# A change to a kernel

A Trainium2 kernel in Tile for eight cores. Each change is traced through the code before it is run; then its result is given, and at the end why.

## The inputs

From the reference program:

~~~python
kernel_name = 'mk_adj_resnorm_d2_adj_1024_38a92d'
def setup_float32(seed: int = 0):
    np.random.seed(seed)
    _w = jnp.asarray
    def _rec_inputs():
        import jax
        import jax.numpy as jnp
        _gk = jax.random.key(0)
        x = -0.0003929 + 0.9999 * jax.random.normal(jax.random.fold_in(_gk, 1), (32, 512, 1024), jnp.float32)
        _w = (1.0 + jnp.arange(512, dtype=jnp.float32)) ** -0.5
        _w = _w / _w.mean()
        _pij = jnp.clip(0.0625 * _w[:, None] * _w[None, :], 0.0, 1.0)
        _a = jax.random.uniform(jax.random.fold_in(_gk, 2), (512, 512)) < _pij
        _a = jnp.logical_or(_a, jnp.swapaxes(_a, -1, -2))
        _a = jnp.logical_or(_a, jnp.eye(512, dtype=bool))
        _af = _a.astype(jnp.float32)
        _af = _af * jax.random.uniform(jax.random.fold_in(_gk, 3), (512, 512), jnp.float32, 0.05, 0.198159)
        adj = _af
        return x, adj
    x, adj = _rec_inputs()
    def _L0_gnn_setup():
        import jax, jax.numpy as jnp
        import numpy as np
        NEG_SLOPE = 0.01
        key = jax.random.key(0)
        k1, k2, k3, k4, k5 = jax.random.split(key, 5)
        B, C, N, O = (32, 512, 1024, 512)
        x = jax.random.normal(k1, (B, C, N), dtype=jnp.float32)
        wq = jax.random.normal(k2, (C,), dtype=jnp.float32) * (1.0 / np.sqrt(C))
        wk = jax.random.normal(k3, (C,), dtype=jnp.float32) * (1.0 / np.sqrt(C))
        wm = jax.random.normal(k4, (O, C), dtype=jnp.float32) * (1.0 / np.sqrt(C))
        bm = jax.random.normal(k5, (O,), dtype=jnp.float32) * 0.01
        return {'x': x, 'wq': wq, 'wk': wk, 'wm': wm, 'bm': bm}
    _L0_gnn_all = _L0_gnn_setup()
    _L0_gnn_in = {k: v for k, v in _L0_gnn_all.items() if k in ('wq', 'wk', 'bm', )}
    del _L0_gnn_all
    def _L1_gnn_setup():
        import jax, jax.numpy as jnp
        import numpy as np
        DIM = 199
        K_HOP = 3
        def _khop_support(n, k):
            A = np.eye(n, dtype=np.float64)
            idx = np.arange(n)
            A[idx, (idx + 1) % n] = 1.0
            A[(idx + 1) % n, idx] = 1.0
            S = np.linalg.matrix_power(A, k)
            return (S > 0).astype(np.float32)
        key = jax.random.key(0)
        kx, kk = jax.random.split(key)
        batch, n, f = (256, DIM, 1024)
        x = jax.random.normal(kx, (batch, n, f), dtype=jnp.float32)
        support = jnp.asarray(_khop_support(n, K_HOP))
        limit = float(np.sqrt(6.0 / (n + n)))
        kernel = jax.random.uniform(kk, (n, n), minval=-limit, maxval=limit, dtype=jnp.float32)
        bias = jnp.zeros((f,), dtype=jnp.float32)
        return {'x': x, 'support': support, 'kernel': kernel, 'bias': bias}
    _L1_gnn_all = _L1_gnn_setup()
    _L1_gnn_in = {k: v for k, v in _L1_gnn_all.items() if k in ('bias', )}
    del _L1_gnn_all
    return {
        "x": x,
        "adj": adj,
        "L0_gnn_wq": _L0_gnn_in["wq"],
        "L0_gnn_wk": _L0_gnn_in["wk"],
        "L0_gnn_bm": _L0_gnn_in["bm"],
        "L1_gnn_bias": _L1_gnn_in["bias"],
    }
def setup_inputs():
    return {k: jnp.asarray(v).astype(jnp.bfloat16) for k, v in setup_float32(0).items()}
~~~

## The kernel

This version passes the check below.

~~~python
import contextlib
import concourse.bass as bass
import concourse.tile as tile
from concourse import mybir
from concourse.libnrt import (
    PhysicalAddress,
    get_dma_mask_from_physical,
    logical_to_physical_core_id,
)
from concourse.masks import make_identity
BF = mybir.dt.bfloat16
F32 = mybir.dt.float32
ALU = mybir.AluOpType
ACTF = mybir.ActivationFunctionType
AX = mybir.AxisListType
ET = mybir.EngineType
P = 128
NB = 4
C = 512
N = 1024
CT = C // P
NT = N // P
S = 6
H = 2
W = 1024 // H
EPS = 1e-5
SLOPE = 0.01
ORDER = """
Y0.5 q1 r0 m1 Y0.6 Y0.7 Y1.7 Y1.6 Y1.1 Y1.3 Y1.5 Y1.0 Y1.2 W0 d0 r1
B0.0 i0 a0 A0.1 A0.2 A0.3 q2 d1 m2 Y1.4 Y2.6 i1 Y2.3 r2 A1.0 A1.1
A1.2 A1.3 Y2.0 q3 d2 Y2.7 Y2.1 Y2.2 O0.0 m3 Y3.1 O0.1 Y3.0 i2 r3 O0.2
Y3.4 O0.3 Y2.4 Y3.6 O1.0 Y2.5 Y3.5 A2.0 O1.1 Y3.2 O1.2 d3 O1.3 A2.1 Y3.7 Y3.3
A2.2 A2.3 i3 A3.0 O2.0 O2.1 A3.1 O2.2 A3.2 O2.3 A3.3 O3.012 O3.3
"""
W_ACT = [(), (0, 3, 6), (5, 6), (1, 2, 3, 4)]
SLACK = [[14.0, 14.0, 9.0, 0.0], [8.0, 9.0, 5.0, 10.0], [5.0, 2.0, 9.0, 9.0], [0.0, 8.0, 7.0, 14.0]]
U = 0.2632
LAT = 0.16
class Op:
    __slots__ = ("eng", "dur", "fn", "deps", "users", "slack", "deadline", "start", "end", "left", "lag")
    def __init__(self, eng, dur, fn, slack, at, lag):
        self.lag = lag
        self.eng, self.dur, self.fn, self.slack = eng, dur, fn, slack
        self.deps, self.users = set(), set()
        self.start, self.end = at, None if at is None else at + dur
class Plan:
    def __init__(self):
        self.ops, self.writers, self.readers, self.turn = [], {}, {}, {}
    def current(self, key):
        if "#" not in key:
            return key
        slot, rest = key.split("#")
        turn, dot, part = rest.partition(".")
        assert self.turn[slot] == int(turn), f"{slot} was taken again before its last use"
        return slot + dot + part
    def op(self, eng, dur, fn, r=(), w=(), slack=None, at=None, lag=0.0):
        o = Op(eng, dur, fn, slack, at, lag)
        r, w = [self.current(key) for key in r], [self.current(key) for key in w]
        for key in r:
            o.deps |= self.writers[key]
        for key in w:
            o.deps |= self.readers.get(key, set()) | self.writers.get(key, set())
        for key in r:
            self.readers.setdefault(key, set()).add(o)
        for key in w:
            self.writers[key], self.readers[key] = {o}, set()
        o.deps.discard(o)
        for d in o.deps:
            d.users.add(o)
        self.ops.append(o)
    def order(self):
        clock = 0.0
        planned = {}
        for o in self.ops:
            if o.eng == "PE":
                clock = max([clock] + [d.end for d in o.deps if d.eng == "IN"])
                planned[o] = clock
                clock += o.dur
        for o in reversed(self.ops):
            own = planned.get(o, 1e9)
            if o.slack is not None:
                last = max([planned[d] for d in self._before(o) if d in planned], default=0.0)
                own = min(own, last + o.slack)
            o.deadline = min([own] + [u.deadline - o.dur - o.lag - LAT for u in o.users])
        free = {"PE": 0.0, "ACT": 0.0, "DVE": 0.0, "POOL": 0.0}
        pe = [o for o in self.ops if o.eng == "PE"]
        for o in self.ops:
            o.left = sum(1 for d in o.deps if d.eng != "IN")
        ready = {e: [o for o in self.ops if o.eng == e and not o.left] for e in free}
        done = []
        pe_next = 0
        def ready_at(o):
            return max([0.0] + [d.end + d.lag + (LAT if d.eng != o.eng else 0.0 if d.eng == "PE" else 0.06) for d in o.deps])
        total = sum(1 for o in self.ops if o.eng != "IN")
        while len(done) < total:
            best = None
            for e in free:
                if e == "PE":
                    if pe_next >= len(pe) or pe[pe_next].left:
                        continue
                    o = pe[pe_next]
                    t = max(free[e], ready_at(o))
                else:
                    if not ready[e]:
                        continue
                    times = [(max(free[e], ready_at(o)), o) for o in ready[e]]
                    tmin = min(t for t, _ in times)
                    t, o = min(((t, o) for t, o in times if t <= tmin + 0.1), key=lambda p: p[1].deadline)
                if best is None or t < best[0]:
                    best = (t, e, o)
            t, e, o = best
            o.start, o.end = t, t + o.dur
            free[e] = o.end
            if e == "PE":
                pe_next += 1
            else:
                ready[e].remove(o)
            for u in o.users:
                u.left -= 1
                if not u.left and u.eng in ready:
                    ready[u.eng].append(u)
            done.append(o)
        self.free = free
        return sorted(done, key=lambda o: o.start)
    def _before(self, o):
        seen, todo = set(), list(o.deps)
        while todo:
            d = todo.pop()
            if d not in seen and d.eng != "IN":
                seen.add(d)
                if d.eng != "PE":
                    todo.extend(d.deps)
        return seen
def input_shard_spec():
    return {"x": (("core_a", "core_b", "hbm"), None, None)}
def kernel(tc, ins, outs):
    nc = tc.nc
    x, adj = ins["x"], ins["adj"]
    wq, wk, bm, bias = ins["L0_gnn_wq"], ins["L0_gnn_wk"], ins["L0_gnn_bm"], ins["L1_gnn_bias"]
    out = outs[0]
    with (
        tc.tile_pool(name="const", bufs=1) as const,
        tc.tile_pool(name="xp", bufs=1) as xp,
        tc.tile_pool(name="wk", bufs=1) as wp,
        tc.tile_pool(name="ps", bufs=1, space=bass.MemoryType.PSUM) as pp,
        tc.tile_pool(name="rx", bufs=1) as rx,
        contextlib.ExitStack() as stack,
    ):
        slots = [rx.tile([P, 7, W], BF, name=f"slot{i}") for i in range(S)]
        cc = stack.enter_context(
            tc.collective(replica_groups=[list(range(8))], shared_outs=[t[:] for t in slots], sems=2 * S + 1)
        )
        arrived, freed, told = cc.sems[:S], cc.sems[S:2 * S], cc.sems[2 * S]
        xs = [xp.tile([P, CT, N], BF, name=f"x{b}") for b in range(NB)]
        adj_sb = const.tile([P, CT, C], BF, name="adj_sb")
        rows = const.tile([12, P], BF, name="rows")
        bias_bf = const.tile([P, N], BF, name="bias_bf")
        for h in range(2):
            nc.sync.dma_start(out=adj_sb[:, 2 * h:2 * h + 2, :],
                              in_=adj[h * 256:(h + 1) * 256, :].rearrange("(t p) m -> p t m", p=P))
        nc.scalar.dma_start(out=rows[0:4, :], in_=wq[:].rearrange("(t p) -> t p", p=P))
        nc.scalar.dma_start(out=rows[4:8, :], in_=wk[:].rearrange("(t p) -> t p", p=P))
        for h in range(2):
            cols = slice(h * 512, (h + 1) * 512)
            nc.sync.dma_start(out=xs[0][:, :, cols], in_=x[0].rearrange("(t p) n -> p t n", p=P)[:, :, cols])
        nc.scalar.dma_start(out=rows[8:12, :], in_=bm[:].rearrange("(t p) -> t p", p=P))
        for b in range(1, NB):
            nc.sync.dma_start(out=xs[b][:], in_=x[b].rearrange("(t p) n -> p t n", p=P))
        nc.sync.dma_start(out=bias_bf[:], in_=bias[:].partition_broadcast(P))
        nc.scalar.preload_act_table_set("natural_log_exp_and_others")
        ident = const.tile([P, P], BF, name="ident")
        make_identity(nc, ident[:])
        warm = const.tile([P, 512], BF, name="warm")
        epst = const.tile([P, 1], F32, name="epst")
        ones32 = const.tile([P, P], BF, name="ones32")
        wqk = const.tile([P, CT, 2], BF, name="wqk")
        wmT = const.tile([P, CT, C], BF, name="wmT")
        nbm = const.tile([P, CT], F32, name="nbm")
        w2 = const.tile([P, CT, C], BF, name="w2")
        def ring(pool, n, shape, dt, name):
            return [pool.tile(shape, dt, name=f"{name}{i}") for i in range(n)]
        bigs = ring(pp, 3, [P, N], F32, "big")
        smls = ring(pp, 2, [P, C], F32, "sml")
        ys = ring(wp, 2, [P, NT, C], BF, "y")
        wts = ring(wp, 2, [P, NT, N], BF, "wt")
        ABs = ring(wp, 2, [P, 2, N], BF, "AB")
        dbs = ring(wp, 1, [P, N], BF, "db")
        dis = ring(wp, 2, [P, N], F32, "di")
        ts_ = ring(wp, 2, [P, N], F32, "tmp")
        zs = ring(wp, 3, [P, N], BF, "z")
        us = ring(wp, 3, [P, N], BF, "u")
        junks = ring(wp, 2, [P, N], BF, "junk")
        x1s = ring(wp, 2, [P, CT, N], BF, "x1")
        qks = ring(wp, 2, [P, NT, 2], F32, "qk")
        qms = ring(wp, 2, [P, 1], BF, "qm")
        qmaxs = ring(wp, 2, [P, 1], F32, "qmax")
        ss = ring(wp, 2, [P, NT], F32, "s")
        tps = ring(wp, 2, [P, 2, NT], F32, "tp")
        acs = ring(wp, 2, [P, NT], F32, "ac")
        bcs = ring(wp, 2, [P, NT], F32, "bc")
        abs_ = ring(wp, 2, [P, 2, NT], BF, "ab")
        bcbs = ring(wp, 2, [P, NT], BF, "bcb")
        r16s = ring(wp, 2, [16, P], BF, "r16")
        scr = [nc.dram_tensor(f"scr{i}", [16, P], BF) for i in range(2)]
        R = 6
        sums, nms, sqs, rss = (ring(wp, R, [P, w], F32, n) for n, w in (("sum", 2), ("nm", 1), ("sq", 1), ("rs", 1)))
        plan = Plan()
        op = plan.op
        count = {"big": 0, "sml": 0, "ln": 0, "tmp": 0, "z": 0, "u": 0}
        def take(kind, n):
            i = count[kind] % n
            count[kind] += 1
            return i
        def big():
            i = take("big", 3)
            plan.turn[f"big{i}"] = count["big"]
            return bigs[i], f"big{i}#{count['big']}"
        def sml():
            i = take("sml", 2)
            plan.turn[f"sml{i}"] = count["sml"]
            return smls[i], f"sml{i}#{count['sml']}"
        op("IN", 0, None, w=["rows"], at=11.9)
        op("IN", 0, None, w=["rows2"], at=16.5)
        op("IN", 0, None, w=["ident"], at=10.5)
        op("IN", 0, None, w=["adj0"], at=11.4)
        op("IN", 0, None, w=["adj1"], at=12.2)
        op("IN", 0, None, w=["x0.0"], at=13.8)
        op("IN", 0, None, w=["x0.1"], at=15.4)
        for b in range(1, NB):
            op("IN", 0, None, w=[f"x{b}.0", f"x{b}.1"], at=16.0 + 3.2 * b)
        op("IN", 0, None, w=["bias"], at=27.0)
        xk = [f"x{b}.{h}" for b in range(NB) for h in range(2)]
        op("DVE", 8.9, None, w=["start"])
        op("ACT", 8.9, None, w=["start_a"])
        op("PE", 8.9, None, w=["start_p"])
        op("DVE", 0.3, lambda: nc.vector.memset(warm[:], 0.0), r=["start"], w=["warm"])
        op("DVE", 0.1, lambda: nc.vector.memset(epst[:], EPS), r=["start"], w=["eps"])
        op("DVE", 0.1, lambda: nc.vector.memset(ones32[:], 1.0 / 32.0), r=["start"], w=["ones"])
        pw, kw = big()
        def warm_mm():
            for i in range(5):
                nc.tensor.matmul(pw[:, (i % 2) * 512:(i % 2 + 1) * 512], lhsT=warm[:, 0:P], rhs=warm[:],
                                 start=True, stop=True)
        op("PE", 2.15, warm_mm, r=["warm"], w=[kw])
        def bf(t, n):
            return t[:].bitcast(BF)[:, 0:n]
        pts = [big() for _ in range(2)]
        def tr(h):
            for t in range(CT):
                for o in (2 * h, 2 * h + 1):
                    c0 = (t % 2) * C + o * P
                    nc.tensor.transpose(bf(pts[t // 2][0], N)[:, c0:c0 + P], adj_sb[:, o, t * P:(t + 1) * P], ident[:])
        def tr_op(h):
            op("PE", 0.86, lambda: tr(h), r=[f"adj{h}", "ident"], w=[pts[0][1], pts[1][1]])
        tr_op(0)
        vt, kv = sml()
        op("PE", 0.1, lambda: nc.tensor.transpose(bf(vt, 8), rows[0:8, :], ident[0:8, 0:8]),
           r=["rows", "ident"], w=[kv])
        op("DVE", 0.1, lambda: nc.vector.tensor_copy(wqk[:].rearrange("p t j -> p j t"),
                                                     bf(vt, 8).rearrange("p (j t) -> p j t", j=2)),
           r=[kv], w=["wqk"])
        tr_op(1)
        for t in range(CT):
            dst, src = wmT[:, t, :], bf(pts[t // 2][0], N)[:, (t % 2) * C:(t % 2 + 1) * C]
            if t % 2:
                op("ACT", 0.5, lambda dst=dst, src=src: nc.scalar.copy(dst, src), r=[pts[t // 2][1]], w=[f"wmT{t}"])
            else:
                op("DVE", 0.4, lambda dst=dst, src=src: nc.vector.tensor_copy(dst, src),
                   r=[pts[t // 2][1]], w=[f"wmT{t}"])
        def late_weights(b):
            vb, kb = sml()
            op("PE", 0.1, lambda: nc.tensor.transpose(bf(vb, 12), rows[:], ident[0:12, 0:12]),
               r=["rows", "rows2", "ident"], w=[kb])
            op("DVE", 0.1, lambda: nc.vector.tensor_scalar(nbm[:], bf(vb, 12)[:, 8:12], -1.0, None, ALU.mult),
               r=[kb], w=["nbm"])
            for t in range(CT):
                def sq(t=t):
                    nc.vector.tensor_tensor(w2[:, t, :], adj_sb[:, t, :], adj_sb[:, t, :], ALU.mult)
                    blk = w2[:, t, t * P:(t + 1) * P]
                    nc.vector.tensor_tensor(blk, blk, ident[:], ALU.add)
                op("DVE", 0.55, sq, r=["adj0", "adj1", "ident", "wmT0", "wmT2"], w=[f"w2.{t}"])
        late = []
        def y_stage(b, js, wide=False):
            if wide:
                bt, kb = big()
            for i, j in enumerate(js):
                if wide:
                    py, kp = bt[:, i * C:(i + 1) * C], kb
                else:
                    tl, kp = sml()
                    py = tl[:]
                def mm(py=py, j=j):
                    for t in range(CT):
                        nc.tensor.matmul(py, lhsT=xs[b][:, t, j * P:(j + 1) * P], rhs=wmT[:, t, :],
                                         start=(t == 0), stop=(t == CT - 1))
                kps = f"{kp}.{i}" if wide else kp
                op("PE", CT * U - 0.01, mm, r=[f"x{b}.{j // 4}", "wmT0", "wmT1", "wmT2", "wmT3"], w=[kp, kps] if wide and i == 0 else [kps])
                late.append((b, j, py, [kp, kps] if wide else [kp]))
        def y_evac():
            for b, j, py, kr in late:
                def evac(b=b, j=j, py=py):
                    nc.scalar.activation(ys[b % 2][:, j, :], py, ACTF.Copy, scale=bcs[b % 2][:, j:j + 1])
                op("ACT", 0.58, evac, r=kr + [f"bc{b % 2}"], w=[f"y{b % 2}.{j}"])
            late.clear()
        def Y(b, js):
            for j in js:
                y_stage(b, [j])
                y_evac()
        def qk_mm(b, between=lambda: None):
            i = b % 2
            tl, kp = sml()
            pq = tl[:, 0:2 * NT].rearrange("p (j c) -> p j c", c=2)
            def mm(js):
                for j in js:
                    for t in range(CT):
                        nc.tensor.matmul(pq[:, j, :], lhsT=xs[b][:, t, j * P:(j + 1) * P], rhs=wqk[:, t, :],
                                         start=(t == 0), stop=(t == CT - 1))
            op("PE", 0.39, lambda: mm(range(4)), r=["wqk", f"x{b}.0"], w=[kp])
            between()
            op("PE", 0.39, lambda: mm(range(4, 8)), r=["wqk", f"x{b}.1"], w=[kp])
            op("DVE", 0.1, lambda: nc.vector.tensor_copy(qks[i][:], pq), r=[kp], w=[f"qk{i}"])
            op("DVE", 0.1, lambda: nc.vector.reduce_max(qms[i][:], qks[i][:, :, 0], AX.X),
               r=[f"qk{i}"], w=[f"qm{i}"])
        def qk_max(b):
            i = b % 2
            q, k = qks[i][:, :, 0], qks[i][:, :, 1]
            pm, kp = sml()
            op("PE", 0.08, lambda: nc.tensor.matmul(pm[:, 0:P], lhsT=qms[i][:, 0:1].to_broadcast([P, P]),
                                                    rhs=ident[:], start=True, stop=True), r=[f"qm{i}", "ident"], w=[kp])
            op("DVE", 0.22, lambda: nc.vector.reduce_max(qmaxs[i][:], pm[:, 0:P], AX.X), r=[kp], w=[f"qx{i}"])
            qx = qmaxs[i][:, 0:1]
            def shift():
                nc.vector.tensor_scalar(ss[i][:], q, qx, None, ALU.subtract)
                nc.vector.tensor_scalar(tps[i][:, 0, :], k, qx, 0.0, ALU.add, ALU.min)
                nc.vector.tensor_scalar(tps[i][:, 1, :], k, qx, 0.0, ALU.add, ALU.max)
            op("DVE", 0.4, shift, r=[f"qk{i}", f"qx{i}"], w=[f"st{i}"])
            def expo():
                nc.scalar.activation(bcs[i][:], ss[i][:], ACTF.Exp, scale=SLOPE)
                nc.scalar.activation(abs_[i][:, 0, :], tps[i][:, 0, :], ACTF.Exp, scale=1.0 - SLOPE)
                nc.scalar.activation(abs_[i][:, 1, :], tps[i][:, 1, :], ACTF.Exp, scale=-(1.0 - SLOPE))
                nc.scalar.activation(acs[i][:], ss[i][:], ACTF.Exp, scale=1.0 - SLOPE)
            op("ACT", 0.5, expo, r=[f"st{i}"], w=[f"bc{i}", f"ab{i}", f"ac{i}"])
            op("DVE", 0.08, lambda: nc.vector.tensor_copy(bcbs[i][:], bcs[i][:]), r=[f"bc{i}"], w=[f"bcb{i}"])
        def ab_rows_mm(b):
            i = b % 2
            for h in range(2):
                pb, kp = big()
                def mm(pb=pb, h=h):
                    for j in range(NT):
                        nc.tensor.matmul(pb[:, j * P:(j + 1) * P], rhs=ident[:],
                                         lhsT=abs_[i][:, h, j:j + 1].to_broadcast([P, P]), start=True, stop=True)
                op("PE", 0.53, mm, r=[f"ab{i}", "ident"], w=[kp])
                op("ACT", 0.92, lambda pb=pb, h=h: nc.scalar.copy(ABs[i][:, h, :], pb[:]), r=[kp], w=[f"AB{i}.{h}"])
        def ab_rows(b):
            if b == 0:
                return ab_rows_mm(b)
            i = b % 2
            tl, kp = sml()
            op("PE", 0.12, lambda: nc.tensor.transpose(bf(tl, N)[0:16, 0:P], abs_[i][:].rearrange("p h j -> p (h j)"),
                                                       ident[:]), r=[f"ab{i}", "ident"], w=[kp])
            op("DVE", 0.1, lambda: nc.vector.tensor_copy(r16s[i][:], bf(tl, N)[0:16, 0:P]), r=[kp], w=[f"r16{i}"])
            op("ACT", 0.1, lambda: nc.scalar.dma_start(out=scr[i][:], in_=r16s[i][:]), r=[f"r16{i}"], w=[f"scr{i}"],
               lag=2.6)
            op("ACT", 0.1, lambda: nc.scalar.dma_start(
                out=ABs[i][:].rearrange("p h n -> p (h n)"),
                in_=scr[i][:].rearrange("a n -> (a n)").partition_broadcast(P)),
               r=[f"scr{i}"], w=[f"AB{i}.0", f"AB{i}.1"], lag=4.5)
        def w_stage(b):
            i = b % 2
            for j in range(NT):
                wj = wts[i][:, j, :]
                if j in W_ACT[b]:
                    op("ACT", 0.97, lambda j=j, wj=wj: nc.scalar.activation(
                        wj, ABs[i][:, 0, :], ACTF.Copy, scale=acs[i][:, j:j + 1]),
                       r=[f"AB{i}.0", f"ac{i}"], w=[f"w{i}.{j}"])
                else:
                    op("DVE", 0.4, lambda j=j, wj=wj: nc.vector.tensor_scalar(
                        wj, ABs[i][:, 0, :], acs[i][:, j:j + 1], None, ALU.mult),
                       r=[f"AB{i}.0", f"ac{i}"], w=[f"w{i}.{j}"])
                op("DVE", 0.6, lambda wj=wj: nc.vector.tensor_tensor(wj, wj, ABs[i][:, 1, :], ALU.max),
                   r=[f"AB{i}.1"], w=[f"w{i}.{j}"])
        def d_sum(b):
            i = b % 2
            pd, kp = big()
            def mm():
                for h in range(2):
                    for j in range(NT):
                        g = 32 * (j % 4)
                        nc.tensor.matmul(pd[g:g + 32, h * 512:(h + 1) * 512],
                                         lhsT=bcbs[i][:, j:j + 1].to_broadcast([P, 32]),
                                         rhs=wts[i][:, j, h * 512:(h + 1) * 512], start=(j < 4), stop=(j >= 4),
                                         tile_position=(0, g))
            op("PE", 1.5, mm, r=[f"bcb{i}"] + [f"w{i}.{j}" for j in range(NT)], w=[kp])
            op("ACT", 0.9, lambda: nc.scalar.copy(dbs[0][:], pd[:]), r=[kp], w=["db"])
        def d_inv(b):
            i = b % 2
            pe, kp = big()
            def mm():
                for h in range(2):
                    nc.tensor.matmul(pe[:, h * 512:(h + 1) * 512], lhsT=ones32[:],
                                     rhs=dbs[0][:, h * 512:(h + 1) * 512], start=True, stop=True)
            op("PE", 2 * U, mm, r=["db", "ones"], w=[kp])
            op("ACT", 0.92, lambda: nc.scalar.activation(dis[i][:], pe[:], ACTF.Ln), r=[kp], w=[f"di{i}"])
            op("ACT", 0.95, lambda: nc.scalar.activation(dis[i][:], dis[i][:], ACTF.Exp, scale=-1.0), w=[f"di{i}"])
        def ln_tail(src, ks, i, halves, dst, kd, slack=None):
            jk = i % 2
            if halves:
                op("DVE", 0.08, lambda: nc.vector.tensor_scalar(nms[i][:], sums[i][:, 0:1], sums[i][:, 1:2], -1.0 / N,
                                                                ALU.add, ALU.mult),
                   r=[f"sum{i}.0", f"sum{i}.1"], w=[f"nm{i}"])
            else:
                op("DVE", 0.08, lambda: nc.vector.tensor_scalar(nms[i][:], sums[i][:, 0:1], -1.0 / N, None, ALU.mult),
                   r=[f"sum{i}.0"], w=[f"nm{i}"])
            op("ACT", 1.14, lambda: nc.scalar.activation(junks[jk][:], src, ACTF.Square, bias=nms[i][:, 0:1],
                                                         accum_out=sqs[i][:]),
               r=[f"nm{i}"] + ks, w=[f"sq{i}", f"junk{jk}"])
            def rstd():
                nc.scalar.activation(rss[i][:], sqs[i][:], ACTF.Ln, scale=1.0 / N, bias=epst[:, 0:1])
                nc.scalar.activation(rss[i][:], rss[i][:], ACTF.Exp, scale=-0.5)
            op("ACT", 0.3, rstd, r=[f"sq{i}", "eps"], w=[f"rs{i}"])
            op("DVE", 0.4, lambda: nc.vector.tensor_scalar(dst, src, nms[i][:, 0:1], rss[i][:, 0:1],
                                                           ALU.add, ALU.mult),
               r=[f"nm{i}", f"rs{i}"] + ks, w=kd, slack=slack)
        def A(b, ts, halves=False):
            i = b % 2
            pas = {t: big() for t in ts}
            def mm(j, hs):
                for t in ts:
                    for h in hs:
                        nc.tensor.matmul(pas[t][0][:, h * 512:(h + 1) * 512], lhsT=ys[i][:, j, t * P:(t + 1) * P],
                                         rhs=wts[i][:, j, h * 512:(h + 1) * 512], start=(j == 0), stop=(j == NT - 1))
            if halves:
                for h in range(2):
                    for j in range(NT):
                        op("PE", U * len(ts), lambda j=j, h=h: mm(j, [h]), r=[f"y{i}.{j}", f"w{i}.{j}"],
                           w=[f"{pas[t][1]}.{h}" for t in ts] + [pas[t][1] for t in ts if h == 0])
            else:
                for j in range(NT):
                    op("PE", 2 * U * len(ts), lambda j=j: mm(j, range(2)), r=[f"y{i}.{j}", f"w{i}.{j}"],
                       w=[f"{pas[t][1]}.{h}" for t in ts for h in range(2)] + [pas[t][1] for t in ts])
            return pas
        def spans(halves):
            return [(h, slice(h * 512, (h + 1) * 512), [h]) for h in range(2)] if halves else [(0, slice(0, N), [0, 1])]
        def A_ln(b, t, pa, halves=False):
            i = b % 2
            pt, kp = pa
            mi, zi, li = take("tmp", 2), take("z", 3), take("ln", R)
            tmp, z = ts_[mi], zs[zi]
            c = 0.6 if halves else 1.0
            for h, cols, hs in spans(halves):
                op("DVE", 1.15 * c, lambda cols=cols: nc.vector.tensor_tensor(tmp[:, cols], pt[:, cols],
                                                                              dis[i][:, cols], ALU.mult),
                   r=[kp, f"di{i}"] + [f"{kp}.{g}" for g in hs], w=[f"tmp{mi}.{g}" for g in hs])
                op("DVE", 1.2 * c, lambda cols=cols, h=h: nc.vector.scalar_tensor_tensor(
                    z[:, cols], tmp[:, cols], nbm[:, t:t + 1], xs[b][:, t, cols], ALU.max, ALU.add,
                    accum_out=sums[li][:, h:h + 1]),
                   r=["nbm"] + [f"tmp{mi}.{g}" for g in hs] + [f"x{b}.{g}" for g in hs],
                   w=[f"z{zi}.{g}" for g in hs] + [f"sum{li}.{h}"])
            ln_tail(z[:], [f"z{zi}.0", f"z{zi}.1"], li, halves, x1s[i][:, t, :], [f"x1{i}.{t}"])
        def O(b, ts, halves=False):
            i = b % 2
            pos = {t: big() for t in ts}
            def mm(t, js, hs):
                for j in js:
                    for h in hs:
                        nc.tensor.matmul(pos[t][0][:, h * 512:(h + 1) * 512], lhsT=w2[:, j, t * P:(t + 1) * P],
                                         rhs=x1s[i][:, j, h * 512:(h + 1) * 512],
                                         start=(j == 0), stop=(j == CT - 1))
            def step(t, j, hs):
                op("PE", U * len(hs), lambda: mm(t, [j], hs), r=[f"x1{i}.{j}", f"w2.{j}"],
                   w=[f"{pos[t][1]}.{h}" for h in hs] + ([pos[t][1]] if 0 in hs else []))
            if halves and len(ts) == 1:
                for h in range(2):
                    for j in range(CT):
                        step(ts[0], j, [h])
            else:
                for j in range(CT - 1):
                    for t in ts:
                        step(t, j, range(2))
                for t in ts:
                    for h in range(2):
                        step(t, CT - 1, [h])
            for t in ts:
                pt, kp = pos[t]
                ui, li = take("u", 3), take("ln", R)
                c = 0.6 if halves else 1.0
                for h, cols, hs in spans(halves):
                    op("DVE", 1.2 * c, lambda pt=pt, ui=ui, li=li, cols=cols, h=h: nc.vector.scalar_tensor_tensor(
                        us[ui][:, cols], pt[:, cols], 1.0, bias_bf[:, cols], ALU.mult, ALU.add,
                        accum_out=sums[li][:, h:h + 1]),
                       r=[kp, "bias"] + [f"{kp}.{g}" for g in hs],
                       w=[f"u{ui}.{g}" for g in hs] + [f"sum{li}.{h}"])
                ln_tail(us[ui][:], [f"u{ui}.0", f"u{ui}.1"], li, halves, xs[b][:, t, :], [f"out{b}.{t}"],
                        slack=SLACK[b][t])
        qk_mm(0, lambda: y_stage(0, [0, 1], wide=True))
        y_stage(0, [2, 3], wide=True)
        qk_max(0)
        y_stage(0, [4])
        y_evac()
        def rows_and_w(b):
            ab_rows(b)
            w_stage(b)
        def A1(b, ts, halves=False):
            pas = A(b, ts, halves)
            for t in ts:
                A_ln(b, t, pas[t], halves)
        held = {}
        def hold(b, ts):
            held.update(A(b, ts))
        def ln_held(b):
            for t in list(held):
                A_ln(b, t, held.pop(t))
        steps = {"q": qk_mm, "m": qk_max, "r": rows_and_w, "d": d_sum, "i": d_inv, "Y": Y, "A": A1, "O": O,
                 "B": hold, "a": ln_held, "W": late_weights}
        for word in ORDER.split():
            name, b, rest = word[0], int(word[1]), [int(c) for c in word[3:].rstrip("h")]
            steps[name](*([b, rest] if rest else [b]), **({"halves": True} if word.endswith("h") else {}))
        order = contextlib.ExitStack()
        order.enter_context(tc.manual_schedule(engines={ET.PE, ET.Activation, ET.DVE}))
        for o in plan.order():
            if o.fn is not None:
                o.fn()
        order.close()
        K = NB * CT * H
        ov = out.rearrange("(r b) c n -> b c r n", b=NB)
        order2 = contextlib.ExitStack()
        order2.enter_context(tc.manual_schedule(engines={ET.SP, ET.Pool}))
        def piece(k):
            tile_, h = divmod(k, H)
            b, t = divmod(tile_, CT)
            return b, t, h, slice(h * W, (h + 1) * W)
        for arm in tc.SwitchCoreId([ET.Pool, ET.SP], n=256):
            rank = arm.logical % 8
            base = arm.logical - rank
            peers = [
                PhysicalAddress.from_phys(logical_to_physical_core_id(base + r, arm.node_id_4), node_id=arm.node_id_4)
                for r in range(8)
            ]
            if rank:
                dst = peers[0]
                mask = get_dma_mask_from_physical(arm.pa.phys, dst.phys)
                for k in range(K):
                    b, t, _, cols = piece(k)
                    s = k % S
                    if k >= S:
                        cc.wait_inc(freed[s], 2, block_collective=True)
                    cc.remote_dma(slots[s][:, rank - 1, :], xs[b][:, t, cols], remote_sem=arrived[s],
                                  pid=dst.pnc, routing_id=dst.rid, dma_engine_mask=mask)
            else:
                total = sum(get_dma_mask_from_physical(p.phys, arm.pa.phys).bit_count() for p in peers[1:])
                cc.wait_entry_barrier(synchronizes=[t[:] for t in slots])
                for k in range(K):
                    b, t, h, cols = piece(k)
                    s = k % S
                    rows_ = slice(t * P, (t + 1) * P)
                    if h == 0:
                        nc.sync.dma_start(out=ov[b, rows_, 0, :], in_=xs[b][:, t, :])
                    cc.wait_inc(arrived[s], total, acquire=[slots[s][:]])
                    nc.sync.dma_start(out=ov[b, rows_, 1:8, cols], in_=slots[s][:])
                    if k + S < K:
                        cc.remote_sem_update_broadcast(freed[s], release=[slots[s][:]], local_sem=told)
                cc.wait_inc(told, (K - S) * nc.gpsimd.remote_dma_broadcast_local_sem_inc,
                            acquire_for_writing=[t[:] for t in slots], block_collective=True)
                for s in range(S):
                    cc.wait_inc(freed[s], 2 * len(range(s, K - S, S)), block_collective=True)
        order2.close()
~~~

## The check

Each version is built for the chip and then run in the instruction-level simulator with its race detector on. The run must end, and the outputs must be finite and agree with the reference within bounds. A version can fail by a data race, a semaphore race, a deadlock, NaN or inf, wrong values, a read of memory that it has not written, or a refusal by the build. The simulator fills memory that was never written with NaN and refuses most reads of bytes that still belong to an earlier tile. Tile gives a tile its slot at its first write; tiles of one tag take their slots in the order in which the code first writes them, while other ready work may be reordered; a deadlock over slots is found when the kernel is built.

## Change 1, to the kernel above

~~~diff
--- before.py
+++ after.py
@@ -32,6 +32,8 @@
 Y3.4 O0.3 Y2.4 Y3.6 O1.0 Y2.5 Y3.5 A2.0 O1.1 Y3.2 O1.2 d3 O1.3 A2.1 Y3.7 Y3.3
 A2.2 A2.3 i3 A3.0 O2.0 O2.1 A3.1 O2.2 A3.2 O2.3 A3.3 O3.012 O3.3
 """
+D_POOL = (0, 1, 2)
+POOL_TS, POOL_STT = 1.0, 1.5
 W_ACT = [(), (0, 3, 6), (5, 6), (1, 2, 3, 4)]
 SLACK = [[14.0, 14.0, 9.0, 0.0], [8.0, 9.0, 5.0, 10.0], [5.0, 2.0, 9.0, 9.0], [0.0, 8.0, 7.0, 14.0]]
 U = 0.2632
@@ -173,6 +175,7 @@
         warm = const.tile([P, 512], BF, name="warm")
         epst = const.tile([P, 1], F32, name="epst")
         ones32 = const.tile([P, P], BF, name="ones32")
+        ones1 = const.tile([P, P], BF, name="ones1")
         wqk = const.tile([P, CT, 2], BF, name="wqk")
         wmT = const.tile([P, CT, C], BF, name="wmT")
         nbm = const.tile([P, CT], F32, name="nbm")
@@ -186,7 +189,8 @@
         ABs = ring(wp, 2, [P, 2, N], BF, "AB")
         dbs = ring(wp, 1, [P, N], BF, "db")
         dis = ring(wp, 2, [P, N], F32, "di")
-        ts_ = ring(wp, 2, [P, N], F32, "tmp")
+        ts_ = ring(wp, 1, [P, N], F32, "tmp")
+        acc = wp.tile([P, N], F32, name="acc")
         zs = ring(wp, 3, [P, N], BF, "z")
         us = ring(wp, 3, [P, N], BF, "u")
         junks = ring(wp, 2, [P, N], BF, "junk")
@@ -236,6 +240,7 @@
         op("DVE", 0.3, lambda: nc.vector.memset(warm[:], 0.0), r=["start"], w=["warm"])
         op("DVE", 0.1, lambda: nc.vector.memset(epst[:], EPS), r=["start"], w=["eps"])
         op("DVE", 0.1, lambda: nc.vector.memset(ones32[:], 1.0 / 32.0), r=["start"], w=["ones"])
+        op("DVE", 0.1, lambda: nc.vector.memset(ones1[:], 1.0), r=["start"], w=["ones1"])
         pw, kw = big()
         def warm_mm():
             for i in range(5):
@@ -379,7 +384,21 @@
                        r=[f"AB{i}.0", f"ac{i}"], w=[f"w{i}.{j}"])
                 op("DVE", 0.6, lambda wj=wj: nc.vector.tensor_tensor(wj, wj, ABs[i][:, 1, :], ALU.max),
                    r=[f"AB{i}.1"], w=[f"w{i}.{j}"])
+        def d_pool(b):
+            i = b % 2
+            for j in range(NT):
+                wj, bj = wts[i][:, j, :], bcs[i][:, j:j + 1]
+                dst = dbs[0] if j == NT - 1 else acc
+                if j == 0:
+                    op("POOL", POOL_TS, lambda wj=wj, bj=bj: nc.gpsimd.tensor_scalar(acc[:], wj, bj, None, ALU.mult),
+                       r=[f"w{i}.0", f"bc{i}"], w=["acc"])
+                else:
+                    op("POOL", POOL_STT, lambda wj=wj, bj=bj, dst=dst: nc.gpsimd.scalar_tensor_tensor(
+                        dst[:], wj, bj, acc[:], ALU.mult, ALU.add),
+                       r=[f"w{i}.{j}", f"bc{i}", "acc"], w=["db" if j == NT - 1 else "acc"])
         def d_sum(b):
+            if b in D_POOL:
+                return d_pool(b)
             i = b % 2
             pd, kp = big()
             def mm():
@@ -397,9 +416,9 @@
             pe, kp = big()
             def mm():
                 for h in range(2):
-                    nc.tensor.matmul(pe[:, h * 512:(h + 1) * 512], lhsT=ones32[:],
+                    nc.tensor.matmul(pe[:, h * 512:(h + 1) * 512], lhsT=ones1[:] if b in D_POOL else ones32[:],
                                      rhs=dbs[0][:, h * 512:(h + 1) * 512], start=True, stop=True)
-            op("PE", 2 * U, mm, r=["db", "ones"], w=[kp])
+            op("PE", 2 * U, mm, r=["db", "ones", "ones1"], w=[kp])
             op("ACT", 0.92, lambda: nc.scalar.activation(dis[i][:], pe[:], ACTF.Ln), r=[kp], w=[f"di{i}"])
             op("ACT", 0.95, lambda: nc.scalar.activation(dis[i][:], dis[i][:], ACTF.Exp, scale=-1.0), w=[f"di{i}"])
         def ln_tail(src, ks, i, halves, dst, kd, slack=None):
@@ -444,7 +463,7 @@
         def A_ln(b, t, pa, halves=False):
             i = b % 2
             pt, kp = pa
-            mi, zi, li = take("tmp", 2), take("z", 3), take("ln", R)
+            mi, zi, li = take("tmp", 1), take("z", 3), take("ln", R)
             tmp, z = ts_[mi], zs[zi]
             c = 0.6 if halves else 1.0
             for h, cols, hs in spans(halves):
@@ -516,7 +535,7 @@
             name, b, rest = word[0], int(word[1]), [int(c) for c in word[3:].rstrip("h")]
             steps[name](*([b, rest] if rest else [b]), **({"halves": True} if word.endswith("h") else {}))
         order = contextlib.ExitStack()
-        order.enter_context(tc.manual_schedule(engines={ET.PE, ET.Activation, ET.DVE}))
+        order.enter_context(tc.manual_schedule(engines={ET.PE, ET.Activation, ET.DVE, ET.Pool}))
         for o in plan.order():
             if o.fn is not None:
                 o.fn()
~~~

### Trace

1. The diff in order:
   - `D_POOL` and the two cost constants are new.
   - A const tile `ones1` [128,128] bf16 is added (256 B per partition).
   - The `tmp` ring shrinks from two tiles to one, and `acc` [128,1024] fp32 is added.
   - A DVE memset fills `ones1`.
   - `d_pool` replaces the PE sum and ACT copy for b = 0, 1, 2.
   - `d_inv` picks `ones1` or `ones32` and also reads key `ones1`.
   - `take("tmp", 1)` matches the shorter ring.
   - `ET.Pool` joins the first manual schedule.
   - By consequence, `d_sum` no longer calls `big()` for three batches, so PSUM slots rotate differently.

2. Space. Minus 4096 B for `tmp1`, plus 4096 B for `acc`, plus 256 B. The large tiles are:
   - `slot` 43008 and `xs` 32768;
   - y/wt/AB 57344, db/di 10240, tmp+acc 8192, z/u/junk 16384, x1 16384;
   - const about 16400 including `ones1`.

   These come to roughly 200.7 thousand bytes, with the small tiles adding little. The Trainium skill's SBUF page puts usable space at about 208 KiB, or 212992 B. The margin is far above 5 KiB.

3. Arithmetic. Does the new sum mean the same as the old one? Formerly partition group g = 32·(j%4) received, in each of 32 rows, the partition sums for j and j+4. `ones32` then summed 128 rows divided by 32, giving the sum over all p and j. Now `acc[p,n]` is the sum over j of `wts[p,j,n]*bcs[p,j]`, and a matrix of 1.0 sums it over p. Both equal the same denominator, replicated over 128 output partitions. `b = 3` keeps the group form and `ones32`. The selector `b in D_POOL` uses the function argument `b`, so it cannot drift to another batch.

4. Rounding and range. `bc = exp(0.01*s)` with s at most 0, so it is positive and at most 1; the w entries are positive. Accumulation is fp32; the j = 7 trip alone writes bf16 into `dbs[0]`. The old path also rounded partial sums to bf16 in `db`, and additionally rounded bc through `bcbs`. The matmul accumulates fp32. Ln receives a positive number, so no NaN arises.

5. `d_pool` by hand, b = 0:
   - j = 0 writes `acc` from `w0.0` and `bc0`, with no prior read of `acc`.
   - j = 1 reads `acc` (writer j = 0) and writes it back.
   - j = 4 does the same after j = 3.
   - j = 7 reads `acc` and writes key `db` into `dbs[0]`.

   The lambdas bind `wj`, `bj` and `dst` as defaults, so late binding does no harm. For b = 1, j = 0 writes `acc`: `o.deps |= self.readers.get(key, set()) | self.writers.get(key, set())` includes the j = 7 reader, so the plan cannot emit it early.

6. `db` has one buffer. Can d1 overwrite it before i0 reads it? ORDER has `d0 ... i0 ... d1 ... i1 ... d2 ... i2 ... d3 ... i3`. Every `d_inv` registers as a reader of `db` before the next writer is created, whether that writer is POOL or ACT. Tile derives its semaphores from the emission order, which respects these edges.

7. Do sources outlive the slower Pool reads? Pool registers reads of `w{i}.{j}` and `bc{i}`. `m2` rewrites `bcs[0]`, and is created after d0. `r2` rewrites `wts[0]` after d0 too. `m3` follows d1, and d2 comes after both `m2` and `r2`. So `expo` and `w_stage` of the later batch depend on the Pool readers, and d2 reads batch 2's data. The question closes on those reader sets.

8. PSUM rotation. Warmup takes big0, adjacency takes big1 and big2, the wide y tiles take big0 and big1, and r0 takes big2 and big0. d0 now takes none, so B0.0 gets big1, i0 gets big2, and `a0` reads big1 before A0.1 takes big0. The held tile therefore is not retaken before `a0`, and `current()` does not assert. Elsewhere one tile is taken and used within its step; O3.012 takes three distinct slots of three and uses them in that call. Each first write of a new turn includes the whole key `kp`, and all readers list `kp`, so the earlier turn's readers are waited for. No half escapes, because PE order follows the first write.

9. `tmp` single. A_ln writes `tmp0.0/.1` on DVE, and the next DVE op reads them. The next A_ln's write waits for that reader by key. `take("tmp", 1)` always returns 0, so `ts_[1]` is never indexed.

10. Pool operands. `wts`, `bcs`, `acc` and `dbs` are all SBUF; PSUM, which the Trainium skill's PSUM page forbids to GpSimd, is not touched. The scalar is a [128,1] fp32 column. Output and `in1` share identical addresses, elementwise. The skill's GPSIMD page warns that consecutive Pool instructions do not synchronise its cores across partitions; here core k reads back only its own 16 partitions, and the `acc` dependency is visible to Tile. Is `scalar_tensor_tensor` itself legal on Pool? The Trainium skill does not say, and nothing printed refuses it, which leaves some risk.

11. Scheduling. `free` already holds a POOL entry, so ready POOL ops are selected and counted in `total`. The PE list stays in creation order, and every dependency points to an earlier-created op, so there is no cycle. Cost errors can change the planned order and the timing, but not the dependencies. Pool then runs the `order2` remote DMAs after its 24 operations; `order.close()` precedes them. None of these operations waits for a remote semaphore, so core 0 and the senders are only delayed. `ident` is traced earlier on its own dependencies.

12. First reads. `ones1` is memset on DVE after `start`, and i0 lists that key. `bcbs` is still written for all batches and d3 reads `bcbs[1]`, written by m3.

13. Weighing. No ordering, space or value fault was found. The riskiest new access is d1's Pool write of the single `dbs[0]`, closed by i0's `r=["db", "ones", "ones1"]`. The residual doubt is acceptance of the Pool `scalar_tensor_tensor` form. The forecast is a pass.

Verdict before the run: it passes the check (chance of passing: 77 in 100).

### Result

The version was refused by the build.

~~~text
ValueError: I-420: Engine Pool is invalid for TensorScalarPtr instruction. Must be DVE. A scalar_tensor_tensor runs only on the Vector engine (DVE), and the compiler refuses the program. Use nc.vector.scalar_tensor_tensor
~~~

## Trying a fix

The message says that a TensorScalarPtr instruction from `scalar_tensor_tensor` is invalid on Pool and must run on DVE. Step 10 left this form as a doubt. Change 1 introduced it with `nc.gpsimd.scalar_tensor_tensor` in `d_pool`. For each b in `D_POOL`, j = 0 takes `tensor_scalar`, and j = 1 to 7 take the refused form: 21 uses from one printed place. Moving them to `nc.vector` would build but would abandon the Pool sum. A repair has to supply the same product and addition in forms that Pool runs: a multiply by the [128,1] column into a scratch tile, then a `tensor_tensor` add of `acc`. The product needs its own tile, because `acc` still holds the running sum and `wts` feeds the later matmuls.

~~~diff
--- before.py
+++ after.py
@@ -192,4 +192,5 @@
         ts_ = ring(wp, 1, [P, N], F32, "tmp")
         acc = wp.tile([P, N], F32, name="acc")
+        prod = wp.tile([P, N], F32, name="prod")
         zs = ring(wp, 3, [P, N], BF, "z")
         us = ring(wp, 3, [P, N], BF, "u")
@@ -394,6 +395,8 @@
                        r=[f"w{i}.0", f"bc{i}"], w=["acc"])
                 else:
-                    op("POOL", POOL_STT, lambda wj=wj, bj=bj, dst=dst: nc.gpsimd.scalar_tensor_tensor(
-                        dst[:], wj, bj, acc[:], ALU.mult, ALU.add),
+                    def mac(wj=wj, bj=bj, dst=dst):
+                        nc.gpsimd.tensor_scalar(prod[:], wj, bj, None, ALU.mult)
+                        nc.gpsimd.tensor_tensor(dst[:], prod[:], acc[:], ALU.add)
+                    op("POOL", POOL_STT, mac,
                        r=[f"w{i}.{j}", f"bc{i}", "acc"], w=["db" if j == NT - 1 else "acc"])
         def d_sum(b):
~~~

The refused form is gone, and both replacements compute `wj * bj + acc` in fp32. The chain through `acc` keeps the single `prod` in order, and Tile sees both accesses. `prod` adds 4096 B, for about 206,900 B of about 212,800. The main risk is that the message names TensorScalarPtr, so the pointer-scalar `tensor_scalar` might be refused too; its text blames only `scalar_tensor_tensor`. A scheduling or race fault hidden by the refusal is less likely. Chance of passing: 80 in 100.

The patched version passed the check.

The pass confirms that the split form removes the refusal and fits in SBUF; it does not show the behaviour on a chip, where the patched version was not run. It cures the fault for the check and adds no order to other work. It also shows that the pointer-scalar `tensor_scalar` is accepted on Pool. The patch gives up the fused Pool instruction and takes 4096 B more; no other place needs mending.

## Why change 1 failed

The deciding rule pairs an instruction form with an engine, and the message itself states it. Operand memory, shapes and ordering play no part in it. Before the change, every `scalar_tensor_tensor` in the kernel was issued through `nc.vector`, in `A_ln` and `O`, and the batch sums ran on PE with an ACT copy.

On a chip. The build refuses this version, so no program exists and nothing reaches a chip.

The trace in hindsight. Step 10 is the place. It asked whether "`scalar_tensor_tensor` itself" is legal on Pool and found that "nothing printed refuses it, which leaves some risk". Lack of a refusal was then treated as acceptance, and step 13 kept it as mere doubt. The printed code gave a warning rather than proof: the arithmetic written in the kernel before the change, each `scalar_tensor_tensor` included, is on `nc.vector`, `nc.scalar` or `nc.tensor`, with no elementwise arithmetic written on `nc.gpsimd`.

The space conclusion of step 2 holds, and the patched version fits even with the further 4096 B of `prod`.

Two details are inexact without bearing on the refusal. Step 4 says s is at most 0, but the maximum passes through the bf16 tile `qms`, so s can come out slightly positive and `bc` slightly above 1; it stays positive. Step 10 says output and `in1` share identical addresses, which holds for j = 1 to 6 only, since j = 7 writes `dbs[0]`.

To carry over. When a change moves an elementwise instruction from the Vector engine to GpSimd, check that exact instruction form for that engine: per this message `scalar_tensor_tensor` is Vector only, while a pointer-scalar `tensor_scalar` followed by `tensor_tensor` was accepted on Pool in the patched version. SBUF-only operands and correct ordering do not settle it.
